# A change to a kernel

A Trainium2 kernel in raw Bass. Each change is traced through the code before it is run; then its result is given, and at the end why.

## The inputs

From the reference program:

~~~python
kernel_name = 'mk_adj_resnorm_d2_adj_r2_974245'
_drawn_inputs = setup_inputs
def setup_inputs(seed: int=0):
    np.random.seed(seed)
    _w = jnp.asarray
    def _rec_inputs():
        import jax
        import jax.numpy as jnp
        _gk = jax.random.key(seed)
        x = -0.0005207 + 1.001 * jax.random.normal(jax.random.fold_in(_gk, 1), (8192, 128), jnp.float32)
        _a = jax.random.bernoulli(jax.random.fold_in(_gk, 2), 0.000244141, (8192, 8192))
        _a = jnp.logical_or(_a, jnp.eye(8192, dtype=bool))
        _af = _a.astype(jnp.float32)
        _af = _af * jax.random.uniform(jax.random.fold_in(_gk, 3), (8192, 8192), jnp.float32, 0.05, 1)
        adj = _af
        return (x, adj)
    x, adj = _rec_inputs()
    def _L0_gnn_setup():
        import jax, jax.numpy as jnp
        import numpy as np
        ALPHA = 0.1
        N, F = (8192, 128)
        key = jax.random.key(seed)
        k1, k2, k3 = jax.random.split(key, 3)
        x = jax.random.normal(k1, (N, F), dtype=jnp.float32)
        adj = jax.random.uniform(k2, (N, N), dtype=jnp.float32)
        h = jax.random.normal(k3, (N, F), dtype=jnp.float32)
        return {'x': x, 'adj': adj, 'h': h}
    _L0_gnn_all = _L0_gnn_setup()
    _L0_gnn_in = {k: v for k, v in _L0_gnn_all.items() if k in ('h',)}
    del _L0_gnn_all
    def _L1_gnn_setup():
        import jax, jax.numpy as jnp
        import numpy as np
        N = 6144
        F_IN = 128
        F_OUT = 128
        key = jax.random.key(seed)
        k1, k2, k3, k4, k5, k6, k7 = jax.random.split(key, 7)
        stdv = 1.0 / np.sqrt(F_OUT)
        return {'feats': jax.random.normal(k1, (N, F_IN), dtype=jnp.float32), 'node_adj': jax.random.normal(k2, (N, N), dtype=jnp.float32), 'edge_adj': jax.random.normal(k3, (N, N), dtype=jnp.float32), 'node_weight': jax.random.uniform(k4, (2 * F_IN, F_OUT), dtype=jnp.float32, minval=-stdv, maxval=stdv), 'node_bias': jax.random.uniform(k5, (F_OUT,), dtype=jnp.float32, minval=-stdv, maxval=stdv), 'edge_weight': jax.random.uniform(k6, (F_IN, F_OUT), dtype=jnp.float32, minval=-stdv, maxval=stdv), 'edge_bias': jax.random.uniform(k7, (F_OUT,), dtype=jnp.float32, minval=-stdv, maxval=stdv)}
    _L1_gnn_all = _L1_gnn_setup()
    _L1_gnn_in = {k: v for k, v in _L1_gnn_all.items() if k in ('node_weight', 'node_bias', 'edge_weight', 'edge_bias')}
    del _L1_gnn_all
    return {'x': x, 'adj': adj, 'L0_gnn_h': _L0_gnn_in['h'], 'L1_gnn_node_weight': _L1_gnn_in['node_weight'], 'L1_gnn_node_bias': _L1_gnn_in['node_bias'], 'L1_gnn_edge_weight': _L1_gnn_in['edge_weight'], 'L1_gnn_edge_bias': _L1_gnn_in['edge_bias']}
def setup_inputs(seed=0):
    import zlib
    import numpy as np
    out = dict(_drawn_inputs(seed))
    spreads = {}
    factors = {}
    for name, (base, spread) in spreads.items():
        noise = np.random.default_rng([zlib.crc32(name.encode()), seed]).standard_normal(out[name].shape)
        drawn = base * np.exp(spread * noise) if base else spread * noise
        out[name] = jnp.asarray(drawn.astype(out[name].dtype))
    for name, factor in factors.items():
        out[name] = (out[name] * factor).astype(out[name].dtype)
    return out
~~~

## The kernel

This version passes the check below. Parts that the changes do not touch are left out, as marked.

~~~python
import concourse.bass as bass
from concourse import mybir
from contextlib import ExitStack
def two_layer_graph_kernel(nc, x, adj, h, wn, bn, we, be, out, x1_rows):
    fp32, bf16, fp16 = mybir.dt.float32, mybir.dt.bfloat16, mybir.dt.float16
    i32, u32 = mybir.dt.int32, mybir.dt.uint32
    ALU = mybir.AluOpType
    ACT = mybir.ActivationFunctionType
    AX = mybir.AxisListType
    P = 128
    N, F = x.shape
    ALPHA, EPS = 0.1, 1e-5
    TILES = N // P
    RING = 4
    LAST = TILES // RING
    SEG = 64
    SEGS = N // SEG
    K1 = 16
    K2 = 8
    BLOCKS = 3
    ITEMS = BLOCKS * P
    GATHERS = [BLOCKS, BLOCKS - 1] * (RING // 2)
    EDGES = (BLOCKS - 1) * P + P // 2
    PARTS = 4
    PW = N // PARTS
    LIFT = 2.0 ** 20
    LARGE = 3.0e38
    SEG_ROW, SEG_NO = range(2)
    FIELDS = 6
    COLUMN, ROW, VALUE = range(3)
    CW = 512
    CB = CW // P
    SLOTS = 4
    TURNS = N // CW // SLOTS
# ... lines 35 to 42 left out
    with ctx:
        def sb(name, shape, dt=fp32):
            return ctx.enter_context(nc.sbuf_tensor(name, shape, dt))
        def pair(name, shape, dt=fp32):
            return [sb(f"{name}{i}", shape, dt) for i in range(2)]
        def ring(name, shape, dt=fp32):
            return [sb(f"{name}{s}", shape, dt) for s in range(RING)]
        def sem(name):
            return ctx.enter_context(nc.semaphore(name))
        ident = sb("ident", [P, P])
        ones = sb("ones", [P, P])
        before = sb("before", [P, P])
        place_no = sb("place_no", [P, K1 + ITEMS], fp16)
        row_no = sb("row_no", [P, P])
# ... lines 57 to 62 left out
        A = pair("adj", [P, N])
# ... lines 64 to 84 left out
        val = pair("val", [P, BLOCKS, K2])
        col = pair("col", [P, BLOCKS, K2], u32)
        held2 = pair("held2_", [P, BLOCKS, K2])
        not_own = pair("not_own", [P, BLOCKS, K2])
        held3 = pair("held3_", [P, BLOCKS, K2])
        left = pair("left", [P, BLOCKS, K2])
        entry2 = pair("entry2_", [P, BLOCKS, K2, FIELDS], bf16)
        place2 = pair("place2_", [P, BLOCKS, K2 + ITEMS], bf16)
        rec2 = pair("rec2_", [P, BLOCKS, FIELDS])
        edge = pair("edge", [P, BLOCKS, 3])
        edge_col = ring("edge_col", [P, BLOCKS], u32)
        edges = sb("edges", [P, TILES, BLOCKS, 3])
        columns = sb("columns", [P, TILES, BLOCKS], u32)
        diag_val = sb("diag_val", [P, TILES, 1])
        diag_pos = sb("diag_pos", [P, TILES, 1])
        deg = sb("deg", [P, TILES, 1])
        cnt = sb("cnt", [P, TILES, BLOCKS])
        largest = sb("largest", [P, TILES, 1])
        ends1 = sb("ends1", [P, TILES, 1])
        ends2 = sb("ends2", [P, TILES, BLOCKS])
        least = sb("least", [P, TILES, 1])
        G = ring("gathered", [P, BLOCKS, F])
        pick = pair("pick", [P, BLOCKS + 1, 2, P])
        X1 = sb("X1", [P, TILES, F])
        X1_turns = X1[:, :, :].rearrange("p (u s) f -> p u s f", s=RING)
# ... lines 110 to 112 left out
        node = pair("node", [P, F])
        stats = pair("stats", [P, 6])
# ... lines 115 to 122 left out
        bank = [ctx.enter_context(nc.psum_tensor(f"bank{i}", [P, 512], fp32)) for i in range(8)]
# ... lines 124 to 129 left out
        proj2 = bank[4:6]
# ... lines 131 to 157 left out
            ("edge_col2_ready", "x1_tile_ready", "pick2_ready", "sums2_ready", "sumsT2_ready", "proj2_ready", "node_ready",
             "var2_ready", "std2_ready", "result_ready", "norm2_step", "scale2_step")]
        columns_ready = sem("columns_ready")
# ... lines 161 to 165 left out
        def need(eng, s, value):
            if not isinstance(value, int) or value > 0:
                eng.wait_ge(s, value)
        def hold(eng, s, value):
            if not isinstance(value, int) or value > 0:
                eng.wait_ge(s, value)
                eng.sem_inc(wait_carrier, 1)
        def of(turn, j, lag):
            t = turn * RING + (j - lag)
            if isinstance(t, int) and not 0 <= t < TILES:
                return None
            return t, (j - lag) % RING, turn + (j - lag) // RING
        def steps(eng, step, lag):
            for j in range(2 * RING):
                step(j // RING, j % RING)
            with eng.Fori(2, LAST) as turn:
                for j in range(RING):
                    step(turn, j)
            for j in range(lag):
                step(LAST + j // RING, j % RING)
# ... lines 186 to 199 left out
                 "node_ready", "var_ready", "std_ready", "tile_done", "step"]
        S = {l: {n: sem(f"general_{n}_{l}") for n in names} for l in (1, 2)}
# ... lines 202 to 204 left out
        def _(sp):
            def loads(turn, j):
                if now := of(turn, j, 0):
                    t, s, _ = now
                    i = s % 2
                    for q in range(PARTS):
                        hold(sp, converted, t * PARTS + (q + 1 - 2 * PARTS))
                        sp.dma_start(A[i][:, q * PW:(q + 1) * PW], adj_tiles[:, t, q * PW:(q + 1) * PW])\
                            .then_inc(adj_landed[i][q], 16)
                if now := of(turn, j, 3):
                    t, s, _ = now
                    hold(sp, var_ready, t - (RING - 1))
                    sp.dma_start(xt[s][:, :], x_blocks[:, t, :]).then_inc(rows_landed[s], 16)
                    sp.dma_start(ht[s][:, :], h_blocks[:, t, :]).then_inc(rows_landed[s], 16)
            steps(sp, loads, 3)
            sp.dma_start(Wn, wn.rearrange("(a p) f -> p a f", p=P)).then_inc(weights_landed, 16)
            sp.dma_start(We, we).then_inc(weights_landed, 16)
            sp.dma_start(bn_row, bn.rearrange("(a f) -> a f", a=1)).then_inc(weights_landed, 16)
            sp.dma_start(be_row, be.rearrange("(a f) -> a f", a=1)).then_inc(weights_landed, 16)
            with sp.Fori(0, LAST) as u:
                hold(sp, x1_ready, u * RING + RING)
                sp.dma_start(x1_turns[:, u, :, :], X1_turns[:, u, :, :]).then_inc(x1_landed, 16)
            with sp.Fori(0, TILES) as t:
                hold(sp, result_ready, t + 1)
                sp.dma_start(out_blocks[:, t, :], X1[:, t, :]).then_inc(out_landed, 16)
            sp.wait_ge(out_landed, 16 * TILES)
            sp.wait_ge(verdict_ready, 1)
            general = sp.value_load(verdict[0:1, 0:1], min_val=0, max_val=1)
            with sp.If(general > 0):
                sp.dma_start(gX, x_blocks).then_inc(g_blocks_landed, 16)
                sp.dma_start(gH, h_blocks).then_inc(g_blocks_landed, 16)
                for l in (1, 2):
                    if l == 2:
                        sp.wait_ge(S[1]["chunk_transposed"], CHUNK0 + TILES * TURNS * SLOTS)
                    sp.sem_inc(S[l]["chunk_transposed"], CHUNK0)
                    with sp.Fori(0, TILES) as t:
                        with sp.Fori(0, TURNS) as u:
                            for s in range(SLOTS):
                                sp.wait_ge(S[l]["chunk_transposed"], (t * TURNS + u) * SLOTS + (s + 1))
                                sp.dma_start(chunk[s], adj_chunks[:, t, u, s, :]).then_inc(chunk_landed[l][s], 16)
                        if l == 2:
                            sp.wait_ge(S[2]["tile_done"], t + 1)
                            sp.dma_start(out_blocks[:, t, :], gH[:, t, :]).then_inc(g_out_landed, 16)
                sp.wait_ge(g_out_landed, 16 * TILES)
        @block.gpsimd
        def _(pool):
# ... lines 251 to 275 left out
            def apart(t, s, own):
                i = s % 2
                for q in range(PARTS):
                    hold(pool, adj_landed[i][q], own * 32 + (s // 2 * 16 + 16))
                hold(pool, diag_ready, t - 1)
                own_block = A[i][:, :].rearrange("p (b c) -> p b c", c=P)[:, t, :]
                gp.tensor_tensor(diag[i][:, :], own_block, ident[:, :], ALU.mult).then_inc(diag_step, 1)
                hold(pool, diag_step, t + 1)
                gp.tensor_tensor(own_block, own_block, diag[i][:, :], ALU.subtract).then_inc(diag_apart, 1)
            def segment_entries(t, i):
                hold(pool, top_ready, t + 1)
                hold(pool, packed1_ready, t - 1)
                gp.tensor_tensor(entry1[i][:, :, SEG_ROW], my_row[:, :], held[i][:, :], ALU.mult)
                gp.tensor_copy(entry1[i][:, :, SEG_NO], top[i][:, :]).then_inc(entry1_ready, 1)
            def segment_gather(t, i, s):
                hold(pool, rec1_ready, t + 1)
# ... lines 292 to 300 left out
                gp.tensor_tensor(own_col[i][:, :], own_col[i][:, :], rec1[i][:, :, SEG_ROW], ALU.add)
                gp.tensor_tensor(base[:, :], base[:, :], base_step[:, :], ALU.add).then_inc(base_step_done, 1)
                hold(pool, index_step, 3 * t + 2)
                gp.tensor_scalar(seg_index[i][:, :], seg_at[i][:, :], 0.0, None, ALU.max).then_inc(index_step, 1)
                hold(pool, index_step, 3 * t + 3)
                for b in range(BLOCKS):
                    gp.indirect_dma_start(
                        out=segs[i][:, b, :], out_offset=None, in_=adj_segments,
                        in_offset=bass.IndirectOffsetOnAxis(ap=seg_index[i][:, b:b + 1], axis=0),
                        bounds_check=N * SEGS - 1, oob_is_err=False).then_inc(segs_gathered[s], 16)
            def edge_gather(t, i, s):
                hold(pool, rec2_ready, t + 1)
                q, e = rec2[i], edge[i]
                gp.tensor_scalar(e[:, :, COLUMN], q[:, :, 1], float(SEG), float(-SEG), ALU.mult, ALU.add)
                gp.tensor_tensor(e[:, :, VALUE], q[:, :, 3], q[:, :, 4], ALU.add).then_inc(edge_step, 1)
                gp.tensor_copy(e[:, :, ROW], q[:, :, 0])
                hold(pool, edge_step, 2 * t + 1)
                gp.tensor_tensor(e[:, :, COLUMN], e[:, :, COLUMN], q[:, :, 2], ALU.add)
                gp.tensor_tensor(e[:, :, VALUE], e[:, :, VALUE], q[:, :, 5], ALU.add).then_inc(edge_step, 1)
                hold(pool, acc_ready, t - (RING - 1))
                hold(pool, edge_step, 2 * t + 2)
                gp.tensor_copy(edges[:, t, :, :], e[:, :, :])
                gp.tensor_scalar(edge_col[s][:, :], e[:, :, COLUMN], 0.0, None, ALU.max).then_inc(edge_ready, 1)
                hold(pool, edge_ready, t + 1)
                for b in range(BLOCKS):
                    gp.indirect_dma_start(
                        out=G[s][:, b, :], out_offset=None, in_=x,
                        in_offset=bass.IndirectOffsetOnAxis(ap=edge_col[s][:, b:b + 1], axis=0),
                        bounds_check=N - 1, oob_is_err=False).then_inc(gathered[s], 16)
            def layer1(turn, j):
                if now := of(turn, j, -1):
                    apart(*now)
                if now := of(turn, j, 1):
                    segment_gather(now[0], now[1] % 2, now[1])
                if now := of(turn, j, 3):
                    edge_gather(now[0], now[1] % 2, now[1])
                if now := of(turn, j, 0):
                    segment_entries(now[0], now[1] % 2)
# ... lines 339 to 341 left out
            with pool.Fori(2, LAST - 1) as turn:
                for j in range(RING):
                    layer1(turn, j)
            for j in range(RING + 3):
                layer1(LAST - 1 + j // RING, j % RING)
            pool.wait_ge(edge_ready, TILES)
            column = edges[:, :, :, COLUMN]
            gp.tensor_scalar(column, column, 0.0, None, ALU.max).then_inc(columns_ready, 1)
            pool.wait_ge(columns_ready, 1)
            last_block = edges[:, :, BLOCKS - 1, COLUMN].rearrange("p (u i) -> p u i", i=2)
            gp.tensor_tensor(last_block[:, :, 0], last_block[:, :, 0], last_block[:, :, 1], ALU.add)\
                .then_inc(columns_ready, 1)
            pool.wait_ge(columns_ready, 2)
            gp.tensor_copy(columns[:, :, :], column).then_inc(columns_ready, 1)
            pool.wait_ge(columns_ready, 3)
            def next_columns(t, s):
                hold(pool, sums2_ready, t - (RING - 1))
                gp.tensor_copy(edge_col[s][:, :], columns[:, t, :]).then_inc(edge_col2_ready, 1)
            def layer2(turn, j):
                if now := of(turn, j, -1):
                    next_columns(*now[:2])
                t, s, _ = of(turn, j, 0)
                hold(pool, sums2_ready, t - (RING - 1) + (s + 1) % 2)
                hold(pool, edge_col2_ready, t + 1)
                for b in range(GATHERS[s]):
                    gp.indirect_dma_start(
                        out=G[s][:, b, :], out_offset=None, in_=x1_rows,
                        in_offset=bass.IndirectOffsetOnAxis(ap=edge_col[s][:, b:b + 1], axis=0),
                        bounds_check=N - 1, oob_is_err=False).then_inc(gathered2[s], 16)
            pool.wait_ge(acc_ready, TILES)
            next_columns(0, 0)
            pool.wait_ge(x1_landed, 16 * LAST)
            for j in range(2 * RING):
                layer2(j // RING, j % RING)
            with pool.Fori(2, LAST - 1) as turn:
                for j in range(RING):
                    layer2(turn, j)
            for j in range(RING):
                layer2(LAST - 1, j)
        @block.tensor
        def _(pe):
            pe.wait_ge(const_ready, 17)
            def segments_before(t, s):
                i = s % 2
                need(pe, top_ready, t + 1)
                nc.tensor.matmul(counts[i][:, 0:1], before[:, :], deg[:, t, :], start=True, stop=True)\
                    .then_inc(counts1_ready, 1)
            def edges_before(t, s):
                i = s % 2
                need(pe, edges_found, t + 1)
                nc.tensor.matmul(edge_counts[i], before[:, :], cnt[:, t, :], start=True, stop=False)
                for b in range(1, BLOCKS):
                    last = nc.tensor.matmul(edge_counts[i][:, b:BLOCKS], ones[:, :], cnt[:, t, 0:BLOCKS - b],
                                            start=False, stop=(b == BLOCKS - 1))
                last.then_inc(counts2_ready, 1)
            def segment_list(t, s):
                i = s % 2
                need(pe, place1_ready, t + 1)
                need(pe, entry1_ready, t + 1)
                need(pe, rec1_ready, t - 1)
                for b in range(BLOCKS):
                    for k in range(K1):
                        at = K1 - k + b * P
                        last = nc.tensor.matmul(packed1[i][:, 2 * b:2 * b + 2], place1[i][:, at:at + P],
                                                entry1[i][:, k, :], start=(k == 0), stop=(k == K1 - 1))
                last.then_inc(packed1_ready, 1)
            def edge_list(t, s):
                i = s % 2
# ... lines 410 to 412 left out
                for to in range(BLOCKS):
                    for b in range(BLOCKS):
                        for k in range(K2):
                            at = K2 - k + to * P - (P // 2 if to == BLOCKS - 1 and i == 1 else 0)
                            last = nc.tensor.matmul(packed2[i][:, FIELDS * to:FIELDS * (to + 1)],
                                                    place2[i][:, b, at:at + P], entry2[i][:, b, k, :],
                                                    start=(b == 0 and k == 0),
                                                    stop=(b == BLOCKS - 1 and k == K2 - 1))
                last.then_inc(packed2_ready, 1)
            def row_sums(t, s, own):
                i = s % 2
                need(pe, gathered[s], own * (16 * BLOCKS) + 16 * BLOCKS)
                need(pe, pick_ready, t + 1)
                need(pe, diag_pick_ready, t + 1)
                need(pe, rows_landed[s], own * 32 + 32)
                need(pe, var_ready, t - 1)
                for b in range(BLOCKS):
                    nc.tensor.matmul(acc1[i][:, 0:F], pick[i][:, b, 1, :], G[s][:, b, :],
                                     start=(b == 0), stop=False)
                nc.tensor.matmul(acc1[i][:, 0:F], pick[i][:, BLOCKS, 1, :], xt[s][:, :], start=False, stop=True)\
                    .then_inc(acc_ready, 1)
            def layer1(turn, j):
                if now := of(turn, j, 4):
                    row_sums(*now)
                if now := of(turn, j, 0):
                    segments_before(*now[:2])
                if now := of(turn, j, 2):
                    edges_before(*now[:2])
                if now := of(turn, j, 0):
                    segment_list(*now[:2])
                if now := of(turn, j, 2):
                    edge_list(*now[:2])
            steps(pe, layer1, 4)
            pe.wait_ge(weights_landed, 64)
            def layer2(turn, j):
                if now := of(turn, j, 0):
                    t, s, own = now
                    i = s % 2
                    need(pe, gathered2[s], own * (16 * GATHERS[s]) + 16 * GATHERS[s])
                    need(pe, x1_tile_ready, t + 1)
                    need(pe, pick2_ready, t + 1)
                    need(pe, sumsT2_ready, t - 1)
                    for b in range(BLOCKS):
                        rows = G[s - i] if b == BLOCKS - 1 else G[s]
                        nc.tensor.matmul(sums2[i][:, 0:2 * P], rows[:, b, :], pick[i][:, b, :, :],
                                         start=(b == 0), stop=False)
                    nc.tensor.matmul(sums2[i][:, 0:2 * P], x1_tile[i], pick[i][:, BLOCKS, :, :],
                                     start=False, stop=True).then_inc(sums2_ready, 1)
                if now := of(turn, j, 1):
                    t, s, _ = now
                    i = s % 2
                    need(pe, sumsT2_ready, t + 1)
                    need(pe, var2_ready, t - 1)
                    node, edge_out = proj2[i][:, 0:F], proj2[i][:, F:2 * F]
                    nc.tensor.matmul(node, sumsT2[i][:, 0, :], Wn[:, 0, :], start=True, stop=False)
                    nc.tensor.matmul(node, ones[0:1, :], bn_row, start=False, stop=True)
                    nc.tensor.matmul(edge_out, sumsT2[i][:, 1, :], We, start=True, stop=False)
                    nc.tensor.matmul(edge_out, ident[:, :], X1[:, t, :], start=False, stop=False)
                    nc.tensor.matmul(edge_out, ones[0:1, :], be_row, start=False, stop=True)\
                        .then_inc(proj2_ready, 1)
            steps(pe, layer2, 1)
            pe.wait_ge(bad_ready, 1)
            nc.tensor.matmul(judged[:, 0:1], ones[:, :], bad_any[:, :], start=True, stop=True).then_inc(judged_ready, 1)
            pe.wait_ge(verdict_ready, 1)
            general = pe.value_load(verdict[0:1, 0:1], min_val=0, max_val=1)
            with pe.If(general > 0):
                pe.wait_ge(g_blocks_landed, 32)
                pe.wait_ge(zero_ready, 1)
                for l in (1, 2):
                    q = S[l]
                    rows = gX if l == 1 else gX1
                    if l == 2:
                        pe.wait_ge(S[1]["tile_done"], TILES)
                    def transposes(n, s, u_turn):
                        pe.wait_ge(chunk_landed[l][s], 16 * u_turn + 16)
                        pe.wait_ge(q["adjT_ready"], n + (ADJT0 - 1))
                        for b in range(CB):
                            last = nc.tensor.transpose(tp[s % 2][:, b * P:(b + 1) * P],
                                                       chunk[s][:, b * P:(b + 1) * P], ident[:, :])
                        last.then_inc(q["chunk_transposed"], 1)
                    def products(n, s, u):
                        pe.wait_ge(q["adjT_ready"], n + (ADJT0 + 1))
                        if l == 2:
                            pe.wait_ge(q["masks_ready"], n + 1)
                        parts = [adjT] if l == 1 else [adjT, posT, negT]
                        for b in range(CB):
                            for a, part in enumerate(parts):
                                last = nc.tensor.matmul(acc[a][:, 0:F], part[s % 2][:, b * P:(b + 1) * P],
                                                        rows[:, u * (SLOTS * CB) + (s * CB + b), :],
                                                        start=False, stop=False, skip_group_check=True)
                        last.then_inc(q["adjT_used"], 1)
                    with pe.Fori(0, TILES) as t:
                        pe.wait_ge(q["acc_free"], t + 1)
# ... lines 506 to 516 left out
                        for a in range(1 if l == 1 else 3):
                            last = nc.tensor.matmul(acc[a][:, 0:F], zero, ident[:, :], start=False, stop=True,
                                             skip_group_check=True)
                        last.then_inc(q["acc_ready"], 1)
                        if l == 2:
                            pe.wait_ge(q["sums_ready"], t + 1)
                            for a in range(3):
                                last = nc.tensor.transpose(tail[:, a * P:(a + 1) * P], sums[:, a, :], ident[:, :])
                            last.then_inc(q["sumsT_made"], 1)
                            pe.wait_ge(q["sumsT_ready"], t + 1)
                            nc.tensor.matmul(proj[:, 0:F], sumsT[:, 1, :], Wn[:, 0, :], start=True, stop=False)
# ... lines 528 to 533 left out
        def _(act):
            act.wait_ge(const_ready, 17)
            def first_magnitudes(t, s, own):
                i = s % 2
                need(act, diag_apart, t + 1)
                need(act, diag_ready, t)
                nc.scalar.activation(discard[:, :], diag[i][:, :], ACT.Copy,
                                     accum_out=diag_val[:, t, :]).then_inc(diag_ready, 1)
                need(act, folded, t - 1)
                magnitudes(t, i, 0)
            def magnitudes(t, i, q):
                nc.scalar.activation(mag[i][:, q * PW:(q + 1) * PW], A[i][:, q * PW:(q + 1) * PW], ACT.Abs,
                                     scale=LIFT).then_inc(converted, 1)
            def diagonal_pick(t, s):
                i = s % 2
                need(act, acc_ready, t - 1)
                nc.scalar.activation(pick[i][:, BLOCKS, 1, :], ident[:, :], ACT.Copy, scale=diag_val[:, t, :])\
                    .then_inc(diag_pick_ready, 1)
            def segment_records(t, s):
                i = s % 2
                need(act, packed1_ready, t + 1)
                need(act, entry2_ready, t - 1)
                nc.scalar.activation(rec1[i][:, :, :], packed1[i][:, 0:2 * BLOCKS].rearrange("p (b c) -> p b c", c=2),
                                     ACT.Copy).then_inc(rec1_ready, 1)
            def edge_records(t, s):
                i = s % 2
                need(act, packed2_ready, t + 1)
                need(act, edge_ready, t - 1)
                packed = packed2[i][:, 0:FIELDS * BLOCKS].rearrange("p (b c) -> p b c", c=FIELDS)
                nc.scalar.activation(rec2[i][:, 0:BLOCKS - 1, :], packed[:, 0:BLOCKS - 1, :], ACT.Copy)
                nc.scalar.activation(rec2[i][:, BLOCKS - 1, :], packed[:, BLOCKS - 1, :], ACT.Copy,
                                     scale=half[:, i:i + 1]).then_inc(rec2_ready, 1)
            def deviation(t, s):
                i = s % 2
                need(act, var_ready, t + 1)
                nc.scalar.activation(std[i][:, :], mv[i][:, 1:2], ACT.Sqrt, bias=eps[:, :]).then_inc(std_ready, 1)
# ... lines 570 to 591 left out
            for j in range(RING + 4):
                layer1(LAST - 1 + j // RING, j % RING)
            def layer2(turn, j):
                if now := of(turn, j, 0):
                    t, s, _ = now
                    i = s % 2
                    need(act, sums2_ready, t - 1)
                    nc.scalar.activation(x1_tile[i], X1[:, t, :], ACT.Copy)
                    for kind, scale in enumerate((diag_pos, diag_val)):
                        last = nc.scalar.activation(pick[i][:, BLOCKS, kind, :], ident[:, :], ACT.Copy,
                                                    scale=scale[:, t, :])
                    last.then_inc(x1_tile_ready, 1)
                if now := of(turn, j, 1):
                    t, s, _ = now
                    i = s % 2
                    need(act, sums2_ready, t + 1)
                    nc.scalar.activation(sumsT2[i], sums2[i][:, 0:2 * P].rearrange("p (a i) -> p a i", a=2),
                                         ACT.Copy).then_inc(sumsT2_ready, 1)
                if now := of(turn, j, 2):
                    t, s, _ = now
                    i = s % 2
                    need(act, proj2_ready, t + 1)
                    need(act, var2_ready, t - 1)
                    nc.scalar.activation(node[i][:, :], proj2[i][:, 0:F], ACT.Relu).then_inc(node_ready, 1)
                if now := of(turn, j, 3):
                    t, s, _ = now
                    i = s % 2
                    need(act, var2_ready, t + 1)
                    nc.scalar.activation(std[i][:, :], mv[i][:, 1:2], ACT.Sqrt, bias=eps[:, :]).then_inc(std2_ready, 1)
            act.wait_ge(x1_ready, TILES)
            act.wait_ge(diag_pos_ready, 1)
            steps(act, layer2, 3)
            act.wait_ge(verdict_ready, 1)
            general = act.value_load(verdict[0:1, 0:1], min_val=0, max_val=1)
            with act.If(general > 0):
                for l in (1, 2):
                    q = S[l]
                    act.sem_inc(q["adjT_ready"], ADJT0)
                    act.sem_inc(q["adjT_used"], USED0)
                    with act.Fori(0, TILES) as t:
                        with act.Fori(0, TURNS) as u:
                            for s in range(SLOTS):
                                n = (t * TURNS + u) * SLOTS + s
                                act.wait_ge(q["chunk_transposed"], n + (CHUNK0 + 1))
# ... lines 636 to 638 left out
                        if l == 2:
                            act.wait_ge(q["proj_ready"], t + 1)
                            nc.scalar.activation(g_node[:, :], proj[:, 0:F], ACT.Relu).then_inc(q["node_ready"], 1)
                        act.wait_ge(q["var_ready"], t + 1)
                        nc.scalar.activation(g_std[:, :], g_mv[:, 1:2], ACT.Sqrt, bias=eps[:, :]).then_inc(q["std_ready"], 1)
        @block.vector
        def _(dve):
            ve = nc.vector
            dve.wait_ge(const_ready, 17)
            FOLDS = 4
# ... lines 649 to 661 left out
            def filled_segments(t, s):
                i = s % 2
                need(dve, folded, t + 1)
                ve.scalar_tensor_tensor(filled[:, :], seg_max[i][:, :], 0.0, seg_no[:, :], ALU.is_gt, ALU.mult)\
                    .then_inc(scan_step, 1)
            def last_8(t, s):
                i = s % 2
                hold(dve, entry1_ready, t - 1)
                hold(dve, scan_step, 4 * t + 1)
                ve.max(top[i][:, 0:8], filled[:, :]).then_inc(scan_step, 1)
            def without_8(t, s):
                i = s % 2
                hold(dve, scan_step, 4 * t + 2)
                ve.match_replace(rest[:, :], top[i][:, 0:8], filled[:, :], 0.0).then_inc(scan_step, 1)
            def next_8(t, s):
                i = s % 2
                hold(dve, scan_step, 4 * t + 3)
                ve.max(top[i][:, 8:16], rest[:, :]).then_inc(scan_step, 1)
            def how_many(t, s):
                i = s % 2
                need(dve, scan_step, 4 * t + 4)
                ve.tensor_scalar(held[i][:, :], top[i][:, :], 0.0, 0.0, ALU.is_gt, ALU.add,
                                 accum_out=deg[:, t, :]).then_inc(top_ready, 1)
            def largest_8(t, s, own):
                i = s % 2
                hold(dve, segs_gathered[s], own * (16 * BLOCKS) + 16 * BLOCKS)
                for b in range(BLOCKS):
                    last = ve.max(val[i][:, b, :], segs[i][:, b, :])
                last.then_inc(found_step, 1)
                ve.tensor_reduce(least[:, t, :], segs[i][:, :, :], AX.XY, ALU.min)
            def where(t, s):
                i = s % 2
                hold(dve, found_step, 4 * t + 1)
                for b in range(BLOCKS):
                    last = ve.max_index(col[i][:, b, :], val[i][:, b, :], segs[i][:, b, :])
                last.then_inc(found_step, 1)
                ve.scalar_tensor_tensor(held2[i][:, :, :], val[i][:, :, :], 0.0,
                                        in_use[i][:, :].unsqueeze(2).to_broadcast([P, BLOCKS, K2]),
                                        ALU.is_gt, ALU.mult).then_inc(found_step, 1)
            def other_than_diagonal(t, s):
                i = s % 2
                need(dve, found_step, 4 * t + 2)
                ve.tensor_tensor(not_own[i][:, :, :], col[i][:, :, :],
                                 own_col[i][:, :].unsqueeze(2).to_broadcast([P, BLOCKS, K2]),
                                 ALU.not_equal).then_inc(found_step, 1)
                ve.tensor_reduce(largest[:, t, :], val[i][:, :, :], AX.XY, ALU.max)
                need(dve, found_step, 4 * t + 3)
                ve.tensor_reduce(cnt[:, t, :], held2[i][:, :, :], AX.X, ALU.add)
            def entries_held(t, s):
                i = s % 2
                need(dve, found_step, 4 * t + 4)
                ve.tensor_tensor(held3[i][:, :, :], held2[i][:, :, :], not_own[i][:, :, :], ALU.mult)\
                    .then_inc(edges_found, 1)
            def segment_places(t, s):
                i = s % 2
                need(dve, counts1_ready, t + 1)
                ve.tensor_tensor(ends1[:, t, :], counts[i][:, 0:1], deg[:, t, :], ALU.add)
                need(dve, packed1_ready, t - 1)
                ve.tensor_scalar(place1[i][:, :], place_no[:, :], counts[i][:, 0:1], None, ALU.is_equal)\
                    .then_inc(place1_ready, 1)
            def edge_entries(t, s):
                i = s % 2
                e = entry2[i]
                need(dve, edges_found, t + 1)
                ve.tensor_tensor(left[i][:, :, :], val[i][:, :, :], held3[i][:, :, :], ALU.mult).then_inc(entry2_step, 1)
                need(dve, packed2_ready, t - 1)
                for field in (SEG_ROW, SEG_NO):
                    ve.tensor_tensor(e[:, :, :, field], rec1[i][:, :, field:field + 1].to_broadcast([P, BLOCKS, K2]),
                                     held3[i][:, :, :], ALU.mult)
                ve.tensor_tensor(e[:, :, :, 2], col[i][:, :, :], held3[i][:, :, :], ALU.mult)
            def value_part(t, s, part):
                i = s % 2
                need(dve, entry2_step, 5 * t + (2 * part - 5))
                ve.tensor_copy(entry2[i][:, :, :, part], left[i][:, :, :]).then_inc(entry2_step if part < 5 else entry2_ready, 1)
            def value_left(t, s, part):
                i = s % 2
                need(dve, entry2_step, 5 * t + (2 * part - 4))
                ve.tensor_tensor(left[i][:, :, :], left[i][:, :, :], entry2[i][:, :, :, part], ALU.subtract)\
                    .then_inc(entry2_step, 1)
            def edge_places(t, s):
                i = s % 2
                need(dve, counts2_ready, t + 1)
                ve.tensor_tensor(ends2[:, t, :], edge_counts[i], cnt[:, t, :], ALU.add)
                need(dve, packed2_ready, t - 1)
                for b in range(BLOCKS):
                    last = ve.tensor_scalar(place2[i][:, b, :], place_no[:, K1 - K2:K1 + ITEMS],
                                            edge_counts[i][:, b:b + 1], None, ALU.is_equal)
                last.then_inc(place2_ready, 1)
            def value_picks(t, s):
                i = s % 2
                need(dve, edge_ready, t + 1)
                need(dve, acc_ready, t - 1)
                for b in range(BLOCKS):
                    last = ve.tensor_scalar(pick[i][:, b, 1, :], row_no[:, :], edges[:, t, b, ROW:ROW + 1],
                                            edges[:, t, b, VALUE:VALUE + 1], ALU.is_equal, ALU.mult)
                last.then_inc(pick_ready, 1)
            def moments(t, s):
                i = s % 2
                need(dve, acc_ready, t + 1)
                ve.scalar_tensor_tensor(r[i][:, :], acc1[i][:, 0:F], 1.0 - ALPHA, xt[s][:, :],
                                        ALU.mult, ALU.add).then_inc(norm_step, 1)
                need(dve, norm_step, 3 * t + 1)
                ve.scalar_tensor_tensor(r[i][:, :], ht[s][:, :], ALPHA, r[i][:, :],
                                        ALU.mult, ALU.add).then_inc(norm_step, 1)
                need(dve, norm_step, 3 * t + 2)
                ve.bn_stats(stats[i][:, :], r[i][:, :]).then_inc(norm_step, 1)
                hold(dve, norm_step, 3 * t + 3)
                ve.bn_aggr(mv[i][:, :], stats[i][:, :]).then_inc(var_ready, 1)
            def scaled(t, s):
                i = s % 2
                need(dve, std_ready, t + 1)
                ve.reciprocal(rstd[i][:, :], std[i][:, :]).then_inc(scale_step, 1)
                need(dve, scale_step, t + 1)
                ve.tensor_scalar(X1[:, t, :], r[i][:, :], mv[i][:, 0:1], rstd[i][:, :],
                                 ALU.subtract, ALU.mult).then_inc(x1_ready, 1)
            def layer1(turn, j):
                new = of(turn, j, 0)
# ... lines 779 to 809 left out
                    segment_places(*new[:2])
                if old:
                    value_part(*old[:2], 4)
                if now := of(turn, j, 3):
                    value_picks(*now[:2])
                if old:
                    value_left(*old[:2], 4)
                    edge_places(*old[:2])
                    value_part(*old[:2], 5)
            steps(dve, layer1, 5)
            dve.wait_ge(diag_ready, TILES)
            ve.tensor_scalar(diag_pos[:, :, 0], diag_val[:, :, 0], 0.0, None, ALU.is_gt).then_inc(diag_pos_ready, 1)
            def both_picks(t, s):
                i = s % 2
                need(dve, sums2_ready, t - 1)
                for b in range(BLOCKS):
                    ve.tensor_scalar(pick[i][:, b, 0, :], row_no[:, :], edges[:, t, b, ROW:ROW + 1], None, ALU.is_equal)
                    last = ve.tensor_scalar(pick[i][:, b, 1, :], row_no[:, :], edges[:, t, b, ROW:ROW + 1],
                                            edges[:, t, b, VALUE:VALUE + 1], ALU.is_equal, ALU.mult)
                last.then_inc(pick2_ready, 1)
            def moments2(t, s):
                i = s % 2
                need(dve, node_ready, t + 1)
                ve.tensor_tensor(r[i][:, :], node[i][:, :], proj2[i][:, F:2 * F], ALU.add).then_inc(norm2_step, 1)
                need(dve, norm2_step, 2 * t + 1)
                ve.bn_stats(stats[i][:, :], r[i][:, :]).then_inc(norm2_step, 1)
                hold(dve, norm2_step, 2 * t + 2)
                ve.bn_aggr(mv[i][:, :], stats[i][:, :]).then_inc(var2_ready, 1)
            def scaled2(t, s):
                i = s % 2
                need(dve, std2_ready, t + 1)
                ve.reciprocal(rstd[i][:, :], std[i][:, :]).then_inc(scale2_step, 1)
                need(dve, scale2_step, t + 1)
                ve.tensor_scalar(X1[:, t, :], r[i][:, :], mv[i][:, 0:1], rstd[i][:, :],
                                 ALU.subtract, ALU.mult).then_inc(result_ready, 1)
            def layer2(turn, j):
                if now := of(turn, j, 0):
                    both_picks(*now[:2])
                if now := of(turn, j, 4):
                    scaled2(*now[:2])
                if now := of(turn, j, 3):
                    moments2(*now[:2])
            steps(dve, layer2, 4)
            dve.wait_ge(edges_found, TILES)
            everywhere = ALU.max
            ve.tensor_reduce(bad[:, 0:1], deg[:, :, 0], AX.X, everywhere)
            ve.tensor_reduce(bad[:, 1:2], largest[:, :, 0], AX.X, everywhere)
            ve.tensor_reduce(bad[:, 2:3], cnt[:, :, :], AX.XY, everywhere)
            ve.tensor_reduce(bad[:, 3:4], ends1[:, :, 0], AX.X, everywhere)
            ve.tensor_reduce(bad[:, 4:5], ends2[:, :, :], AX.XY, everywhere)
            ve.tensor_reduce(bad[:, 5:6], least[:, :, 0], AX.X, ALU.min)
            ve.tensor_reduce(bad[:, 6:7], diag_val[:, :, 0], AX.X, ALU.min).then_inc(verdict_step, 1)
            dve.wait_ge(verdict_step, 1)
            ve.tensor_scalar(bad[:, 0:1], bad[:, 0:1], float(K1), None, ALU.is_ge)
# ... lines 864 to 866 left out
            ve.tensor_scalar(bad[:, 4:5], bad[:, 4:5], float(EDGES), None, ALU.is_gt)
            ve.tensor_scalar(bad[:, 5:7], bad[:, 5:7], 0.0, None, ALU.is_lt).then_inc(verdict_step, 1)
            dve.wait_ge(verdict_step, 2)
            ve.tensor_reduce(bad_any[:, :], bad[:, 0:7], AX.X, ALU.add).then_inc(bad_ready, 1)
            dve.wait_ge(judged_ready, 1)
            ve.tensor_scalar(verdict[:, :], judged[0:1, 0:1], 0.0, None, ALU.is_gt).then_inc(verdict_ready, 1)
            dve.wait_ge(verdict_ready, 1)
            general = dve.value_load(verdict[0:1, 0:1], min_val=0, max_val=1)
            with dve.If(general > 0):
                dve.wait_ge(g_blocks_landed, 32)
                nc.vector.memset(zero, 0.0).then_inc(zero_ready, 1)
                for l in (1, 2):
                    q = S[l]
                    dve.sem_inc(q["acc_free"], FREE0)
                    STEPS = 4
                    with dve.Fori(0, TILES) as t:
                        done = [0]
                        def step(ins):
                            done[0] += 1
                            ins.then_inc(q["step"], 1)
                            dve.wait_ge(q["step"], t * STEPS + done[0])
                        if l == 2:
                            with dve.Fori(0, TURNS) as u:
                                for s in range(SLOTS):
# ... lines 891 to 894 left out
                                    nc.vector.tensor_scalar(negT[s % 2], adjT[s % 2], 0.0, None, ALU.is_lt)\
                                        .then_inc(q["masks_ready"], 1)
                        dve.wait_ge(q["acc_ready"], t + 1)
                        if l == 1:
                            step(nc.vector.scalar_tensor_tensor(g_r[:, :], acc[0][:, 0:F], 1.0 - ALPHA, gX[:, t, :],
# ... lines 900 to 902 left out
                        else:
                            for a in range(3):
                                last = nc.vector.tensor_copy(sums[:, a, :], acc[a][:, 0:F])
                            last.then_inc(q["sums_ready"], 1)
                            dve.wait_ge(q["sumsT_made"], t + 1)
                            nc.vector.tensor_copy(sumsT, tail[:, 0:3 * P].rearrange("p (a i) -> p a i", a=3))\
                                .then_inc(q["sumsT_ready"], 1)
                            dve.wait_ge(q["node_ready"], t + 1)
                            step(nc.vector.tensor_tensor(g_r[:, :], g_node[:, :], proj[:, F:2 * F], ALU.add))
                            step(nc.vector.tensor_tensor(g_r[:, :], g_r[:, :], gX1[:, t, :], ALU.add))
# ... lines 913 to 922 left out
_INS = ["x", "adj", "L0_gnn_h", "L1_gnn_node_weight", "L1_gnn_node_bias", "L1_gnn_edge_weight", "L1_gnn_edge_bias"]
def kernel(**inputs):
# ... lines 925 to 930 left out
    for name in _INS:
        a = _np.ascontiguousarray(inputs[name])
        arrays[f"in_{name}"] = a
        args.append(nc.dram_tensor(f"in_{name}", a.shape, _mybir.dt.from_np(a.dtype), kind="ExternalInput").ap())
    shape = inputs["x"].shape
    args.append(nc.dram_tensor("out_0", shape, _mybir.dt.float32, kind="ExternalOutput").ap())
    args.append(nc.dram_tensor("x1_rows", shape, _mybir.dt.float32, kind="Internal").ap())
# ... lines 938 to 941 left out
~~~

## The check

Each version is built for the chip and then run in the instruction-level simulator with its race detector on. The run must end, and the outputs must be finite and agree with the reference within bounds. A version can fail by a data race, a semaphore race, a deadlock, NaN or inf, wrong values, a read of memory that it has not written, or a refusal by the build. The simulator fills memory that was never written with NaN and refuses most reads of bytes that still belong to an earlier tile.

## Change 1, to the kernel above

~~~diff
--- before.py
+++ after.py
@@ -94,7 +94,6 @@
         edge = pair("edge", [P, BLOCKS, 3])
         edge_col = ring("edge_col", [P, BLOCKS], u32)
         edges = sb("edges", [P, TILES, BLOCKS, 3])
-        columns = sb("columns", [P, TILES, BLOCKS], u32)
         diag_val = sb("diag_val", [P, TILES, 1])
         diag_pos = sb("diag_pos", [P, TILES, 1])
         deg = sb("deg", [P, TILES, 1])
@@ -351,15 +350,7 @@
             last_block = edges[:, :, BLOCKS - 1, COLUMN].rearrange("p (u i) -> p u i", i=2)
             gp.tensor_tensor(last_block[:, :, 0], last_block[:, :, 0], last_block[:, :, 1], ALU.add)\
                 .then_inc(columns_ready, 1)
-            pool.wait_ge(columns_ready, 2)
-            gp.tensor_copy(columns[:, :, :], column).then_inc(columns_ready, 1)
-            pool.wait_ge(columns_ready, 3)
-            def next_columns(t, s):
-                hold(pool, sums2_ready, t - (RING - 1))
-                gp.tensor_copy(edge_col[s][:, :], columns[:, t, :]).then_inc(edge_col2_ready, 1)
             def layer2(turn, j):
-                if now := of(turn, j, -1):
-                    next_columns(*now[:2])
                 t, s, _ = of(turn, j, 0)
                 hold(pool, sums2_ready, t - (RING - 1) + (s + 1) % 2)
                 hold(pool, edge_col2_ready, t + 1)
@@ -368,16 +359,8 @@
                         out=G[s][:, b, :], out_offset=None, in_=x1_rows,
                         in_offset=bass.IndirectOffsetOnAxis(ap=edge_col[s][:, b:b + 1], axis=0),
                         bounds_check=N - 1, oob_is_err=False).then_inc(gathered2[s], 16)
-            pool.wait_ge(acc_ready, TILES)
-            next_columns(0, 0)
             pool.wait_ge(x1_landed, 16 * LAST)
-            for j in range(2 * RING):
-                layer2(j // RING, j % RING)
-            with pool.Fori(2, LAST - 1) as turn:
-                for j in range(RING):
-                    layer2(turn, j)
-            for j in range(RING):
-                layer2(LAST - 1, j)
+            steps(pool, layer2, 0)
         @block.tensor
         def _(pe):
             pe.wait_ge(const_ready, 17)
@@ -467,7 +450,6 @@
                     nc.tensor.matmul(node, sumsT2[i][:, 0, :], Wn[:, 0, :], start=True, stop=False)
                     nc.tensor.matmul(node, ones[0:1, :], bn_row, start=False, stop=True)
                     nc.tensor.matmul(edge_out, sumsT2[i][:, 1, :], We, start=True, stop=False)
-                    nc.tensor.matmul(edge_out, ident[:, :], X1[:, t, :], start=False, stop=False)
                     nc.tensor.matmul(edge_out, ones[0:1, :], be_row, start=False, stop=True)\
                         .then_inc(proj2_ready, 1)
             steps(pe, layer2, 1)
@@ -601,6 +583,8 @@
                         last = nc.scalar.activation(pick[i][:, BLOCKS, kind, :], ident[:, :], ACT.Copy,
                                                     scale=scale[:, t, :])
                     last.then_inc(x1_tile_ready, 1)
+                if now := of(turn, j, -2):
+                    edge_columns(*now[:2])
                 if now := of(turn, j, 1):
                     t, s, _ = now
                     i = s % 2
@@ -618,9 +602,22 @@
                     i = s % 2
                     need(act, var2_ready, t + 1)
                     nc.scalar.activation(std[i][:, :], mv[i][:, 1:2], ACT.Sqrt, bias=eps[:, :]).then_inc(std2_ready, 1)
+            def edge_columns(t, s):
+                need(act, sums2_ready, t - (RING - 1))
+                nc.scalar.activation(edge_col[s][:, :], edges[:, t, :, COLUMN], ACT.Copy).then_inc(edge_col2_ready, 1)
+            act.wait_ge(columns_ready, 2)
+            act.wait_ge(acc_ready, TILES)
+            edge_columns(0, 0)
+            edge_columns(1, 1)
             act.wait_ge(x1_ready, TILES)
             act.wait_ge(diag_pos_ready, 1)
-            steps(act, layer2, 3)
+            for j in range(2 * RING):
+                layer2(j // RING, j % RING)
+            with act.Fori(2, LAST - 1) as turn:
+                for j in range(RING):
+                    layer2(turn, j)
+            for j in range(RING + 3):
+                layer2(LAST - 1 + j // RING, j % RING)
             act.wait_ge(verdict_ready, 1)
             general = act.value_load(verdict[0:1, 0:1], min_val=0, max_val=1)
             with act.If(general > 0):
@@ -819,36 +816,66 @@
             steps(dve, layer1, 5)
             dve.wait_ge(diag_ready, TILES)
             ve.tensor_scalar(diag_pos[:, :, 0], diag_val[:, :, 0], 0.0, None, ALU.is_gt).then_inc(diag_pos_ready, 1)
-            def both_picks(t, s):
+            def picks(t, s, blocks, kind):
                 i = s % 2
                 need(dve, sums2_ready, t - 1)
-                for b in range(BLOCKS):
-                    ve.tensor_scalar(pick[i][:, b, 0, :], row_no[:, :], edges[:, t, b, ROW:ROW + 1], None, ALU.is_equal)
-                    last = ve.tensor_scalar(pick[i][:, b, 1, :], row_no[:, :], edges[:, t, b, ROW:ROW + 1],
-                                            edges[:, t, b, VALUE:VALUE + 1], ALU.is_equal, ALU.mult)
-                last.then_inc(pick2_ready, 1)
+                for b in blocks:
+                    row = edges[:, t, b, ROW:ROW + 1]
+                    if kind == 0:
+                        last = ve.tensor_scalar(pick[i][:, b, 0, :], row_no[:, :], row, None, ALU.is_equal)
+                    else:
+                        last = ve.tensor_scalar(pick[i][:, b, 1, :], row_no[:, :], row,
+                                                edges[:, t, b, VALUE:VALUE + 1], ALU.is_equal, ALU.mult)
+                if kind == 1 and BLOCKS - 1 in blocks:
+                    last.then_inc(pick2_ready, 1)
+            def with_x1(t, s):
+                i = s % 2
+                need(dve, proj2_ready, t + 1)
+                ve.tensor_tensor(r[i][:, :], X1[:, t, :], proj2[i][:, F:2 * F], ALU.add).then_inc(norm2_step, 1)
+            def with_node(t, s):
+                i = s % 2
+                need(dve, node_ready, t + 1)
+                need(dve, norm2_step, 3 * t + 1)
+                ve.tensor_tensor(r[i][:, :], r[i][:, :], node[i][:, :], ALU.add).then_inc(norm2_step, 1)
+            def statistics(t, s):
+                i = s % 2
+                need(dve, norm2_step, 3 * t + 2)
+                ve.bn_stats(stats[i][:, :], r[i][:, :]).then_inc(norm2_step, 1)
             def moments2(t, s):
                 i = s % 2
-                need(dve, node_ready, t + 1)
-                ve.tensor_tensor(r[i][:, :], node[i][:, :], proj2[i][:, F:2 * F], ALU.add).then_inc(norm2_step, 1)
-                need(dve, norm2_step, 2 * t + 1)
-                ve.bn_stats(stats[i][:, :], r[i][:, :]).then_inc(norm2_step, 1)
-                hold(dve, norm2_step, 2 * t + 2)
+                hold(dve, norm2_step, 3 * t + 3)
                 ve.bn_aggr(mv[i][:, :], stats[i][:, :]).then_inc(var2_ready, 1)
-            def scaled2(t, s):
+            def inverse_deviation(t, s):
                 i = s % 2
                 need(dve, std2_ready, t + 1)
                 ve.reciprocal(rstd[i][:, :], std[i][:, :]).then_inc(scale2_step, 1)
+            def scaled2(t, s):
+                i = s % 2
                 need(dve, scale2_step, t + 1)
                 ve.tensor_scalar(X1[:, t, :], r[i][:, :], mv[i][:, 0:1], rstd[i][:, :],
                                  ALU.subtract, ALU.mult).then_inc(result_ready, 1)
             def layer2(turn, j):
-                if now := of(turn, j, 0):
-                    both_picks(*now[:2])
-                if now := of(turn, j, 4):
-                    scaled2(*now[:2])
-                if now := of(turn, j, 3):
-                    moments2(*now[:2])
+                new = of(turn, j, 0)
+                old = of(turn, j, 3)
+                older = of(turn, j, 4)
+                if older:
+                    inverse_deviation(*older[:2])
+                if old:
+                    with_x1(*old[:2])
+                if new:
+                    picks(*new[:2], range(0, 1), 0)
+                if older:
+                    scaled2(*older[:2])
+                if old:
+                    with_node(*old[:2])
+                if new:
+                    picks(*new[:2], range(1, BLOCKS), 0)
+                if old:
+                    statistics(*old[:2])
+                if new:
+                    picks(*new[:2], range(0, BLOCKS), 1)
+                if old:
+                    moments2(*old[:2])
             steps(dve, layer2, 4)
             dve.wait_ge(edges_found, TILES)
             everywhere = ALU.max
~~~

### Trace

1. The hunks in order.
 - SBUF `columns` ([P, 64, 3] u32) goes.
 - Pool: the third `columns_ready` step, `next_columns` and the `acc_ready` wait go. `layer2` is driven by `steps(pool, layer2, 0)`.
 - PE: the `ident` × `X1[:, t, :]` matmul leaves the `edge_out` group in `proj2[i]`.
 - ACT: `edge_columns` writes `edge_col[s]` two tiles ahead and increments `edge_col2_ready`. The loop is peeled at both ends.
 - DVE: `both_picks` becomes `picks`. `moments2` and `scaled2` are split into small steps. `norm2_step` goes from 2 to 3 per tile. `X1` is added on DVE, and `proj2` is read after `proj2_ready`.

2. Loop trips, with TILES = 64, RING = 4, LAST = 16.
 - Pool `steps` with lag 0 runs tiles 0..7, then turns 2..15 (tiles 8..63), then no tail. Each tile is gathered once.
 - ACT runs tiles 0..7 (columns 2..9), turns 2..14 (tiles 8..59, columns 10..61), then j = 0..6 from turn 15 (tiles 60..66, columns 62 and 63, then `None`).
 - With the two calls before the loop, columns 0..63 are each written once, in order. The peel at `Fori(2, LAST - 1)` keeps the symbolic `t + 2` at 61 or less, so no index leaves `edges`.

3. Who writes the bytes that `edge_columns` reads? Pool writes `edges[..., COLUMN]`, clamps it (`columns_ready` 1), and adds the two members of the last block (`columns_ready` 2). ACT waits `act.wait_ge(columns_ready, 2)` before its first call. The second step itself follows `pool.wait_ge(columns_ready, 1)`. Nothing writes COLUMN later, so this read is ordered.

4. Is the operand legal and exact? ACT reads fp32 [P, 3] at a step of 3 elements in SBUF and writes u32 [P, 3] in SBUF. The Trainium skill (ScalarE: Activation LUTs) gives fp32 internal compute, and a plain copy is among the engine's operations. The columns are whole numbers below 8192, exact in fp32. The output is SBUF, so the 4-byte PSUM write rule is not involved.

5. Can `edge_col[s]` be overwritten under a gather? Tile t overwrites tile t−4's indices. The line `need(act, sums2_ready, t - (RING - 1))` means tile t−4's sums are done, and PE waited the full `gathered2[s]` count for them. For t = 6: sums2 of tiles 0..2 done, slot 2 last used by tile 2. For tiles 0..3 the earlier users are layer 1's gathers, and ACT waits `acc_ready` 64, each of which follows `gathered[s]`. This closes.

6. Does the removed Pool `acc_ready` wait leave `G` exposed to layer 1's matmuls? The first gather waits `edge_col2_ready` 1, incremented by ACT after `act.wait_ge(acc_ready, TILES)`. Pool also keeps `x1_landed`, which follows all of X1. In layer 2, an even slot waits sums2 of t−2: tile 4 needs tiles 0 and 1 done, the two readers of `G[0]`'s third block. An odd slot waits t−3. `G` is covered.

7. Could ACT's new place for `edge_columns` close a cycle? At ACT step n it needs sums2_ready n−1, the same value that the `x1_tile` copy above it already awaited. It supplies columns for n+2, while the awaited sums, through tile n−2, need columns made at ACT step n−4 or before the loop. At n = 0 and 1 no positive wait exists. Before the loop, `columns_ready` and `acc_ready` depend only on layer 1 work that ACT has already issued. No cycle there.

8. DVE at step n: `inverse_deviation(n-4)` needs ACT step n−1. That step needs `var2_ready` for tile n−4, made at DVE step n−1. `with_x1(n-3)` needs PE step n−2, which needs `pick2_ready` of tile n−2 from DVE step n−2, and sumsT2 of tile n−3 from ACT step n−2. `with_node(n-3)` needs ACT step n−1. `picks(n)` needs sums2 of tile n−2. Every need lies in an earlier step. At n = 3: proj2_ready 1 and node_ready 1. At n = 67: `older` is tile 63 alone. The pipeline advances and drains.

9. Counts on `norm2_step`: tile t produces 3t+1 (`with_x1`), 3t+2 (`with_node`), 3t+3 (`statistics`), with no other increments. The waits 3t+1, 3t+2 and 3t+3 match, so each read-after-write of `r` and `stats` on the same engine is held, as the VectorE page demands. `scaled2` waits `scale2_step` t+1, and its `mv` came before `std2_ready`.

10. `X1`: `with_x1(t)` reads X1[t], written in layer 1. Its `proj2_ready` wait reaches back through PE and `x1_tile_ready` to ACT's `x1_ready` 64. `scaled2(t)` overwrites it a step later, after `norm2_step` advanced. The store to `x1_rows` was awaited by Pool before any gather, so it precedes these sums. ACT's copy of X1[t] precedes `x1_tile_ready`. PE no longer reads X1 there. The sum is the same: node + edge projection + bias + X1.

11. `proj2` reuse: PE's tile t waits `var2_ready` t−1, meaning tile t−2's `bn_aggr` finished. That follows `with_node`, hence both ACT's Relu read and DVE's read. The edge_out group still begins with `start=True` on We and ends with `stop=True` on the bias. Its start comes after the node group has closed, so clearing the bank's bits harms nothing.

12. Do ACT and DVE meet in one PSUM bank? ACT reads `proj2[i][:, 0:F]` after `proj2_ready`, and DVE now reads `proj2[i][:, F:2 * F]` after the same semaphore. Formerly DVE waited `node_ready` first. Nothing orders these two reads. The Trainium skill (PSUM) states that a ScalarE read with a VectorE read of one bank and quadrant raises a collision on silicon, even at disjoint columns. So the hazard is real for the chip. The bytes are disjoint and both accesses are reads, so as a memory race there is no conflicting pair. Whether the check's bank test counts two reads is not settled by the printed lines. This stays the open point.

13. `picks` order: kind 0 for blocks 0, then 1..2, then kind 1 for 0..2. Only the last carries `pick2_ready`, behind the others on the same in-order engine. All six pick planes are written, and each call first waits sums2_ready t−1. ACT fills block index 3 under its own wait. PE waits both semaphores, and no plane is left unwritten.

14. Weighing: values, counts, slots and progress all close. The riskiest new write is ACT's into `edge_col[s]`, closed by `need(act, sums2_ready, t - (RING - 1))`. The one remaining danger is the unordered pair of reads in `proj2[i]`'s bank. It concerns reads of disjoint columns, so results in the simulator should stay right. The forecast is a pass, with a bank conflict as the likeliest failure.

Verdict before the run: it passes the check (chance of passing: 62 in 100).

### Result

The version failed with a data race.

~~~text
PsumBankConflict: PSUM bank conflict (core 0): Activation READ(bank4) and the earlier DVE READ(bank4) both use PSUM bank 4, partitions 0-31, and nothing orders them: the earlier instruction is DVE instruction #2964 and engine Activation is only synchronized with DVE instructions through #2957.
Prior Instruction I-6768 : DVE TensorTensor wait:S[proj2_ready]>=1 out=[dt.float32@r0_set:[[128, 128], [1, 128]]] in=[dt.float32@X1_set:[[8192, 128], [1, 128]], dt.float32@bank4_set+128:[[512, 128], [1, 128]]] op=AluOpType.add  update:S[norm2_step]++1
Current Instruction I-4885 : ACT Activation wait:S[proj2_ready]>=1 out=[dt.float32@node0_set:[[128, 128], [1, 128]]] in=[dt.float32@bank4_set:[[512, 128], [1, 128]], 0, 1, 0] func=ActivationFunctionType.Relu  update:S[node_ready]++1
~~~

## Trying a fix

Step 12 found this: DVE #2964 (I-6768) is `with_x1(0, 0)`, ACT's I-4885 is the Relu, and both wait only `proj2_ready` 1 before reading `bank4`. ACT's knowledge of DVE ends at #2957. The repair makes DVE's read wait for `node_ready`, as before the change.

~~~diff
--- before.py
+++ after.py
@@ -831,5 +831,5 @@
             def with_x1(t, s):
                 i = s % 2
-                need(dve, proj2_ready, t + 1)
+                need(dve, node_ready, t + 1)
                 ve.tensor_tensor(r[i][:, :], X1[:, t, :], proj2[i][:, F:2 * F], ALU.add).then_inc(norm2_step, 1)
             def with_node(t, s):
~~~

`node_ready` t+1 follows the Relu's read and, through ACT's wait, `proj2_ready` t+1 and `x1_ready`. The next Relu on that bank waits `var2_ready`, after DVE's read. No cycle arises: DVE step n needs ACT step n−1, which needs only PE and DVE work through step n−2. Counts and space are unchanged. The remaining risk is a later fault hidden by this one, perhaps in the looped part or in ACT's index copies. Chance of passing: 88 in 100.

The patched version passed the check.

The run confirms that the `node_ready` wait settles the two reads; it was not run on a chip. The patch cures the fault, and the added wait changes the order at tile 0 alone. From DVE step 4 on, `inverse_deviation(n-4)` stands ahead of `with_x1(n-3)` and waits `std2_ready` for a Sqrt that ACT, an in-order engine, issues after the Relu of tile n−3. What the patch gives up is the overlap of that first Relu with DVE's `X1` add and with the picks issued before `with_node`. `with_node`'s own wait is now redundant. The forecast's "needs only PE and DVE work through step n−2" holds only up to the Relu: the later Sqrt waits for DVE step n−1, still earlier, so no cycle arises.

## Why change 1 failed

The deciding rule, shown by the message and stated by the Trainium skill's PSUM page, is that two engines may not use one bank and quadrant unordered. Before the change, `moments2` waited for the Relu's completion increment ahead of its read of `proj2`. A chip would be exposed too: the page reports error 1004, and that colliding readers mostly get wrong data, when the two streams overlap.

The trace in hindsight. Step 12 found the exact pair and cited the right rule, but left open whether the check counts two reads. Its "Nothing orders these two reads" is true of tile 0 alone, the tile in the message: step 8 had noted that `inverse_deviation(n-4)` needs ACT step n−1, and in that step the Relu of tile n−3 comes before the Sqrt. The result reports the bank conflict as a data race, so bank use counts apart from byte overlap. Step 14 erred: it named a bank conflict as the likeliest failure, yet forecast a pass because "results in the simulator should stay right".

Step 11 is sound for PE's reuse of the bank, but it did not cover the order between the two readers. Step 8 holds in its dependencies, and step 9's counts agree with the code. The patched version's pass showed no second fault.

To carry over. When a change moves one engine's access to PSUM ahead of a wait on another engine, check whether any other wait keeps the two apart in the same bank and quadrant, in the first iterations too; two unordered reads of disjoint columns conflict as well.
